# A change to a kernel

A Trainium2 kernel in raw Bass. Each change is traced through the code before it is run; then its result is given, and at the end why.

## The inputs

The reference program's inputs, by name, type and shape:

~~~text
x: float32 [16, 128, 512]
ctx_2048: float32 [16, 128, 512]
L0_attn_Wq: float32 [512, 512]
L0_attn_Wk: float32 [512, 128]
L0_attn_Wv: float32 [512, 128]
L0_attn_Wo: float32 [512, 512]
L0_attn_b_out: float32 [512]
L0_xattn_Wq: float32 [128, 128]
L0_xattn_bq: float32 [128]
L0_xattn_Wk: float32 [128, 128]
L0_xattn_bk: float32 [128]
L0_xattn_Wv: float32 [128, 128]
L0_xattn_bv: float32 [128]
L0_xattn_Wo: float32 [128, 128]
L0_xattn_bo: float32 [128]
L0_ffn_ln1_w: float32 [512]
L0_ffn_ln2_w: float32 [512]
L0_ffn_Wq: float32 [512, 512]
L0_ffn_Wk: float32 [512, 512]
L0_ffn_Wv: float32 [512, 512]
L0_ffn_Wo: float32 [512, 512]
L0_ffn_A: float32 [512, 16]
L0_ffn_B: float32 [16, 2048]
L0_ffn_W_in_base: float32 [2048, 512]
L0_ffn_W_up_base: float32 [2048, 512]
L0_ffn_W_down: float32 [512, 2048]
L1_attn_Wq: float32 [512, 512]
L1_attn_Wk: float32 [512, 512]
L1_attn_Wv: float32 [512, 512]
L1_attn_Wo: float32 [512, 512]
L1_attn_gamma: float32 [32]
L1_attn_beta: float32 [32]
L1_ffn_router_w: float32 [64, 512]
L1_ffn_router_bias: float32 [64]
L1_ffn_gate_w: float32 [64, 128, 512]
L1_ffn_up_w: float32 [64, 128, 512]
L1_ffn_down_w: float32 [64, 512, 128]
L1_ffn_sh_gate_w: float32 [2, 512, 512]
L1_ffn_sh_up_w: float32 [2, 512, 512]
L1_ffn_sh_down_w: float32 [2, 512, 512]
~~~

## The kernel

This version passes the check below. Parts that the changes do not touch are left out, as marked.

~~~python
import concourse.bass as bass
from concourse import mybir
from contextlib import ExitStack
F32 = mybir.dt.float32
BF16 = mybir.dt.bfloat16
F32R = mybir.dt.float32r
U32 = mybir.dt.uint32
ACT = mybir.ActivationFunctionType
ALU = mybir.AluOpType
AX = mybir.AxisListType
P = 128
B = 16
# ... lines 13 to 16 left out
class Phase:
    def __init__(self, nc):
        self.nc, self.ctx, self.sems = nc, ExitStack(), []
# ... lines 20 to 27 left out
    def sb(self, name, shape, dt=F32):
        return self.ctx.enter_context(self.nc.sbuf_tensor(name, shape, dt))
    def ps(self, name, shape, dt=F32):
        return self.ctx.enter_context(self.nc.psum_tensor(name, shape, dt))
    def sb_at(self, name, shape, dt, offset):
        return self.nc.alloc_sbuf_tensor_at(name, shape, dt, offset=FIRST_BYTE + offset)
    def ps_shared(self, shapes):
        with ExitStack() as ctx:
            return [ctx.enter_context(self.nc.psum_tensor(name, shape, F32)) for name, shape in shapes]
# ... lines 37 to 45 left out
def cross_attention(nc, tag, H, x_in, q_stack, k_stack, v_rows, x_out, half_d, dt, wo_d=None, bo_d=None, place=None, earlier=None):
    C = P // H
    L = 512
# ... lines 49 to 68 left out
    BANKS = 3
# ... lines 70 to 76 left out
    with Phase(nc) as ph:
        sem, sb = ph.sem, ph.sb
# ... lines 79 to 83 left out
        s1_ps, st_ps, o_ps = ph.ps_shared([(f"{tag}_s1", [P, 2, 2, L]), (f"{tag}_st", [P, BANKS, L]), (f"{tag}_o", [P, L])])
# ... lines 85 to 266 left out
        x_new = sb(f"{tag}_x_new", [P, 2, L])
# ... lines 268 to 272 left out
        with block:
# ... lines 274 to 387 left out
            def _(act):
# ... lines 389 to 395 left out
                def copy_o(it, j):
# ... lines 397 to 403 left out
                    nc.scalar.activation(o_raw[:, n % 4, :], o_ps[:, :], ACT.Copy).then_inc(o_copied, 1)
# ... lines 405 to 416 left out
            def _(dve):
# ... lines 418 to 431 left out
                def layer_norm(b, step):
# ... lines 433 to 439 left out
                    if step == 2:
                        dve.wait_ge(ln_step, b * 3 + 2)
                        nc.vector.tensor_scalar(var_eps[:, :], mv[:, 1:2], LN_EPS, None, ALU.add).then_inc(ln_step, 1)
# ... lines 443 to 477 left out
            def _(pool):
                pool.wait_ge(const_ld, 16 * NCONST)
                def gather_o(it, jb):
# ... lines 481 to 486 left out
                    pool.dma_start(sums[:, :], o_dram[bass.ds(b, 1), :, :, :].rearrange(
                        "o g (h r) (k w) -> (o g h) r k w", r=SR, w=QW)[:, C, :, :]).then_inc(sums_moved, 16)
# ... lines 489 to 491 left out
                    pool.dma_start(o_all[:, :], o_dram[bass.ds(b, 1), :, :, :].rearrange(
                        "o g (h r) t -> (o g h) r t", r=SR)[:, 0:C, :]).then_inc(o_moved, 16)
# ... lines 494 to 503 left out
                def normalize(b, i, rnd):
# ... lines 505 to 512 left out
                    if not PROJ:
# ... lines 514 to 517 left out
                        nc.gpsimd.tensor_tensor(y[:, :], o_norm[:, :], x_res[:, i % 2, :], ALU.add).then_inc(y_done, 1)
# ... lines 519 to 522 left out
                def store_x(b, i):
                    pool.wait_ge(x_done, b + 1)
                    pool.sem_inc(passed_pool, 1)
                    pool.dma_start(x_out[bass.ds(b, 1), :, :].rearrange("o p t -> p (o t)"),
                                   x_new[:, i % 2, :]).then_inc(x_stored, 16)
# ... lines 528 to 578 left out
def gate_attention(nc, tag, x_in, h_t_out, mod_out, wq_d, wk_d, wv_d, wo_d, a_d, ln_d, ident_d, half_d,
                   ident_bf_d, mask_d, mask_t_d):
    R = 16
    SCALE = HD ** -0.5
    N = 4 * P
    AHEAD = 5
    BLOCKS = 2 * DK
    with Phase(nc) as ph:
        sem, sb = ph.sem, ph.sb
# ... lines 588 to 622 left out
        proj_ps = ph.ps(f"{tag}_proj", [P, 2, D])
        sc_ps = ph.ps(f"{tag}_sc", [P, NJ, D])
        o_ps = ph.ps(f"{tag}_o", [P, D])
        misc_ps = ph.ps(f"{tag}_misc", [P, D])
# ... lines 627 to 644 left out
        def wait_x1_free(eng, n):
            if n >= 8:
                eng.wait_ge(qk_full, BLOCKS * ((n - 8) // 4 + 1))
                eng.wait_ge(v_full, n - 7)
        with nc.Block() as block:
# ... lines 650 to 702 left out
            def _(pe):
# ... lines 704 to 729 left out
                def project_first(c):
                    if c >= B:
                        return
                    if c >= AHEAD:
                        pe.wait_ge(v_done, c - 4)
# ... lines 735 to 745 left out
                def project_v(n):
# ... lines 747 to 749 left out
                    else:
                        pe.wait_ge(v_done, n)
# ... lines 752 to 759 left out
                def scores(b):
                    if b % 4 == 0:
                        pe.wait_ge(qk_done, BLOCKS * (b // 4 + 1))
# ... lines 763 to 796 left out
                def values(b):
                    pe.wait_ge(v_done, b + 1)
# ... lines 799 to 857 left out
            def _(act):
# ... lines 859 to 874 left out
                def weights_hi(which):
                    act.wait_ge(w_ld[which], 16)
                    nc.scalar.activation(w_hi[:, which, :, :], w_raw[:, which % 2, :, :], ACT.Copy).then_inc(w_hi_done, 1)
                def take_qk(k):
# ... lines 879 to 882 left out
                    nc.scalar.activation((q_t, k_t)[which][:, g % 2, f, :], proj_ps[:, k % 2, :], ACT.Copy,
                                         scale=(SCALE, 1.0)[which]).then_inc(qk_done, 1)
                def take_v(n):
# ... lines 886 to 888 left out
                    nc.scalar.activation(v[:, n % 2, :], proj_ps[:, 0, :], ACT.Copy).then_inc(v_done, 1)
# ... lines 890 to 895 left out
                def tanh(b):
# ... lines 897 to 899 left out
                    nc.scalar.activation(mod[:, b % 2, :], misc_ps[0:R, 0:P], ACT.Tanh).then_inc(mod_done, 1)
# ... lines 901 to 920 left out
                nc.scalar.activation(wo_a[:, :, :].rearrange("p f r -> p (f r)"), misc_ps[:, 0:DK * R], ACT.Copy
# ... lines 922 to 940 left out
            def _(dve):
# ... lines 942 to 944 left out
                def mean(n):
# ... lines 946 to 948 left out
                    nc.vector.tensor_scalar(mean_eps[:, :], sumsq[:, :], 1.0 / D, RMS_EPS, ALU.mult, ALU.add
# ... lines 950 to 954 left out
                def take_x(n):
                    dve.wait_ge(tr_full, n + 1)
                    src = proj_ps[:, 1, :].rearrange("p (f t) -> p f t", f=DK)
# ... lines 958 to 994 left out
                def normalize(b):
# ... lines 996 to 998 left out
                    nc.vector.reciprocal(recip[:, :], misc_ps[:, :]).then_inc(recip_done, 1)
# ... lines 1000 to 1002 left out
                    nc.vector.tensor_tensor(o_norm[:, :], o_ps[:, :], recip[:, :], ALU.mult).then_inc(o_normed, 1)
# ... lines 1004 to 1045 left out
def grouped_attention(nc, tag, x_in, x_t_in, x_out, wq_d, wk_d, wv_d, wo_d, bo_d, cos_d, sin_d, parity_d,
                      ident_d, half_d, ident_bf_d, mask_d, mask_t_d, ctx_in, next_w, next_bias_d, next_v_bias_d, next_cos_d,
                      next_sin_d, q_stack, k_stack, v_rows, head):
    KV, C, I = 8, 16, 4
    N = 4 * P
    BLOCKS = I + 1
    QUERY, KEY = slice(0, N), slice(N, N + P)
    RAWS = 3
    AT_FIRST = BLOCKS + 2
    SWAP = [c - c % 16 + (c % 16 + 8) % 16 for c in range(32)]
    with Phase(nc) as ph:
        sem, sb = ph.sem, ph.sb
# ... lines 1058 to 1061 left out
        x_t = sb(f"{tag}_x_t", [P, 2, DK, N])
# ... lines 1063 to 1096 left out
        x_new = sb(f"{tag}_x_new", [P, 2, D])
        next_wq, next_wk, next_wv = [sb(f"{tag}_next_w{n}", [P, P]) for n in "qkv"]
        next_bias = sb(f"{tag}_next_bias", [P, 2])
        q_bias = sb(f"{tag}_q_bias", [P, 1])
        next_v_bias = sb(f"{tag}_next_v_bias", [P, D])
        next_cos = sb(f"{tag}_next_cos", [P, N])
        next_sin = sb(f"{tag}_next_sin", [P, N])
        ctx = sb(f"{tag}_ctx", [P, 2, D])
        whole = sb(f"{tag}_whole", [P, 2, N])
# ... lines 1106 to 1112 stand in the diff
        w_ld = [sem(f"{tag}_w_ld{i}") for i in range(4)]
        xt_ld = [sem(f"{tag}_xt_ld{i}") for i in range(8)]
        res_ld = [sem(f"{tag}_res_ld{i}") for i in range(2)]
        x_stored = [sem(f"{tag}_x_stored{i}") for i in range(2)]
        ctx_ld = [sem(f"{tag}_ctx_ld{i}") for i in range(2)]
        high_done, low_done, part_stored = [[sem(f"{tag}_{n}{i}") for i in "qk"]
                                            for n in ("high_done", "low_done", "part_stored")]
        next_v_stored = sem(f"{tag}_next_v_stored")
        names = ("zeroed set_done w_hi_done w_lo_done x_hi_done x_lo_first x_lo_done qk_full raw_done swapped cos_done "
                 "sin_done rope_done pad_done v_full v_done s1_full max_done mT_full m_step m_ld st_full exp_done o_full "
                 "sums_full recip_done o_normed proj_full x_biased y_done ln_step rstd_done x_done "
                 "q_bias_done next_v_full next_v_done").split()
        (zeroed, set_done, w_hi_done, w_lo_done, x_hi_done, x_lo_first, x_lo_done, qk_full, raw_done, swapped, cos_done,
         sin_done, rope_done, pad_done, v_full, v_done, s1_full, max_done, mT_full, m_step, m_ld, st_full, exp_done, o_full,
         sums_full, recip_done, o_normed, proj_full, x_biased, y_done, ln_step, rstd_done, x_done,
         q_bias_done, next_v_full, next_v_done) = [
             sem(f"{tag}_{n}") for n in names]
        consts = [(cos, cos_d[:, KEY]), (sin, sin_d[:, KEY]), (parity, parity_d), (ident, ident_d),
                  (ident_bf, ident_bf_d), (mask, mask_d), (mask_t, mask_t_d), (minus_half, half_d), (bo, bo_d),
                  (next_bias, next_bias_d), (next_wq, next_w[0]), (next_wk, next_w[1]), (next_wv, next_w[2]),
                  (next_v_bias, next_v_bias_d), (next_cos, next_cos_d[:, N:2 * N]), (next_sin, next_sin_d[:, N:2 * N])]
        NCONST = len(consts)
        def tokens(n):
            return slice(n % 4 * P, (n % 4 + 1) * P)
# ... lines 1137 to 1144 stand in the diff
                return []
            return [[BLOCKS * g, BLOCKS * g + 1], [BLOCKS * g + 2], [BLOCKS * g + 3], [BLOCKS * g + 4]][r]
        def values_of(step):
            return step // 4 + 1 if step % 4 == 2 and step < 12 else 0
        place, count = {}, 0
        for k in range(AT_FIRST):
            place[0, k] = k
            count += 1
        for b in range(B + 3):
            blocks = blocks_of(b + 1)
            turns = [(1, b - 3)] * (b >= 3) + [(2, b)] * (b < B) + [(0, k) for k in blocks]
            for n, turned in enumerate(turns):
                place[turned] = count + n
# ... lines 1158 to 1163 stand in the diff
        with nc.Block() as block:
            @block.sync
            def _(sp):
                def load(n):
                    if n >= 8:
                        sp.wait_ge(x_hi_done, n - 7)
                        sp.wait_ge(x_lo_first, n - 7)
                        sp.wait_ge(v_full, (n - 8) // 4 + 1)
                    sp.dma_start(x_t[:, n // 4 % 2, :, tokens(n)], x_t_in[n, :, :, :]).then_inc(xt_ld[n % 8], 16)
# ... lines 1173 to 1183 left out
                def store(b):
                    sp.wait_ge(x_done, b + 1)
                    sp.dma_start(x_out[b, :, :], x_new[:, b % 2, :]).then_inc(x_stored[b % 2], 16)
                def load_ctx(n):
                    if n >= 2:
                        sp.wait_ge(next_v_full, n - 1)
                    sp.dma_start(ctx[:, n % 2, :], ctx_in[n, :, :]).then_inc(ctx_ld[n % 2], 16)
                def store_part(stack, which, n):
                    sp.wait_ge(low_done[which], n + 1)
                    for p in range(2):
                        sp.dma_start(stack_block(stack, n, p, C), part[:, which, p, :].bitcast(F32)
                                     ).then_inc(part_stored[which], 16)
                def store_v(n):
                    sp.wait_ge(next_v_done, n + 1)
                    sp.dma_start(v_rows[n, :, :].rearrange("(k p) c -> p k c", p=P),
                                 next_v[:, :].rearrange("p (k c) -> p k c", c=P)).then_inc(next_v_stored, 16)
# ... lines 1200 to 1216 left out
                for b in range(B):
# ... lines 1218 to 1232 left out
                    if b == B - 5:
                        sp.wait_ge(qk_full, at(0, 4 * BLOCKS - 1) + 1)
# ... lines 1235 to 1255 left out
            def _(pe):
                def project(k):
                    g = k // BLOCKS
                    if k % BLOCKS == 0:
                        pe.wait_ge(x_hi_done, 4 * (g + 1))
                        if g < 2:
                            pe.wait_ge(x_lo_first, 4 * (g + 1))
                        else:
                            pe.wait_ge(x_lo_done, 4 * (g - 1))
                    if g == 0:
# ... lines 1266 to 1317 stand in the diff
                def scores(b, half):
                    if b % 4 == 0:
                        pe.wait_ge(rope_done, at(0, BLOCKS * (b // 4) + 2 + 2 * half) + 1)
                        pe.wait_ge(pad_done, 2 * (b // 4 + 1))
                    for j in range(4):
                        if half == 1:
                            pe.wait_ge(max_done, 8 * b + j + 1)
                        elif b > 0:
# ... lines 1326 to 1341 left out
                def scores_t(b, half):
                    for j in range(4):
                        if half == 1:
                            pe.wait_ge(exp_done, 8 * b + j + 1)
                        elif j == 0:
# ... lines 1347 to 1362 left out
                def values(b):
                    pe.wait_ge(v_done, 2 * (b // 4 + 1))
                    if b > 0:
                        pe.wait_ge(o_normed, b)
                    for half in range(2):
                        pe.wait_ge(exp_done, 8 * b + 4 * half + 4)
                        for j in range(4):
                            mm = nc.tensor.matmul(o_ps[32 * j:32 * j + 32, :], v_pad[:, b // 4 % 2, b % 4, 2 * j + half, :],
# ... lines 1371 to 1373 left out
                def sums(b):
                    if b > 0:
                        pe.wait_ge(y_done, b)
                    for half in range(2):
                        for j in range(4):
                            mm = nc.tensor.matmul(misc_ps[32 * j:32 * j + 32, :], ones_pad[:, half, :],
# ... lines 1380 to 1382 left out
                def project_o(b, half):
# ... lines 1384 to 1387 left out
                    for i in (2 * half, 2 * half + 1):
                        mm = nc.tensor.matmul(misc_ps[:, :], o_norm[:, i * P:(i + 1) * P], wo[:, i, :],
# ... lines 1390 to 1393 left out
                for k in range(1, BLOCKS):
# ... lines 1395 to 1398 left out
                first, second = blocks_of(0)
# ... lines 1400 to 1404 left out
                for b in range(B):
                    blocks = blocks_of(b + 1)
# ... lines 1407 to 1416 left out
                    if values_of(b + 1):
                        project_v(values_of(b + 1))
                    for k in blocks[:-1]:
# ... lines 1420 to 1423 left out
                    for k in blocks[-1:]:
# ... lines 1425 to 1441 left out
            def _(act):
                def x_high(n):
                    act.wait_ge(xt_ld[n % 8], 16 * (n // 8 + 1))
                    wait_x_free(act, n)
                    nc.scalar.activation(x_hi[:, n // 4 % 2, :, tokens(n)], x_t[:, n // 4 % 2, :, tokens(n)], ACT.Copy
                                         ).then_inc(x_hi_done, 1)
                def weights_high(k):
                    act.wait_ge(w_ld[min(k, 1)], 16)
                    nc.scalar.activation(w_hi[:, :, columns(k)], w_raw[:, :, columns(k)], ACT.Copy).then_inc(w_hi_done, 1)
                def take(kind, n):
                    s = at(kind, n)
                    act.wait_ge(qk_full, s + 1)
                    if s >= RAWS:
                        act.wait_ge(swapped, s - RAWS + 1)
# ... lines 1456 to 1467 stand in the diff
                    if n > 0:
                        act.wait_ge(part_stored[kind - 1], 32 * n)
                    nc.scalar.activation(part[:, kind - 1, 0, :], whole[:, kind - 1, :], ACT.Copy
                                         ).then_inc(high_done[kind - 1], 1)
                def pad_k(g):
                    act.wait_ge(rope_done, at(0, BLOCKS * g) + 1)
# ... lines 1474 to 1477 left out
                    for half in range(2):
                        nc.scalar.activation(k_pad[:, g % 2, half, :], k_rope[:, :], ACT.Copy, scale=parity[:, half:half + 1]
                                             ).then_inc(pad_done, 1)
                def take_v(g):
                    act.wait_ge(v_full, g + 1)
                    if g < 2:
                        act.wait_ge(zeroed, g + 1)
                    else:
                        act.wait_ge(o_full, 4 * (g - 1))
# ... lines 1487 to 1493 stand in the diff
                        act.wait_ge(st_full, 8 * b + 4 * half + j + 1)
                        if b > 0:
                            act.wait_ge(sums_full, b)
                        nc.scalar.activation(probs[:, half, j, :], sc_ps[:, j, :], ACT.Exp).then_inc(exp_done, 1)
                weights_high(0)
                for n in range(4):
                    x_high(n)
                for k in range(1, BLOCKS):
                    weights_high(k)
                for k in range(BLOCKS):
# ... lines 1504 to 1511 left out
                for k in blocks_of(0):
                    take(0, k)
                for b in range(B):
                    blocks = blocks_of(b + 1)
# ... lines 1516 to 1522 left out
                    if values_of(b + 1):
                        take_v(values_of(b + 1))
                    for k in blocks[:-1]:
# ... lines 1526 to 1528 left out
                    for k in blocks[-1:]:
# ... lines 1530 to 1541 left out
            def _(dve):
                nc.vector.memset(ones_r[:, :].bitcast(F32), 1.0).then_inc(set_done, 1)
                for half in range(2):
                    nc.vector.memset(ones_pad[:, half, C * half:C * half + C], 1.0).then_inc(set_done, 1)
                    nc.vector.memset(ones_pad[:, half, C - C * half:2 * C - C * half], 0.0).then_inc(set_done, 1)
                def x_low(n):
                    dve.wait_ge(x_hi_done, n + 1)
                    nc.vector.tensor_tensor(x_lo[:, n // 4, :, tokens(n)], x_t[:, n // 4, :, tokens(n)],
                                            x_hi[:, n // 4, :, tokens(n)], ALU.subtract).then_inc(x_lo_first, 1)
                def weights_low(k):
                    dve.wait_ge(w_hi_done, k + 1)
                    nc.vector.tensor_tensor(w_lo[:, :, columns(k)], w_raw[:, :, columns(k)], w_hi[:, :, columns(k)],
                                            ALU.subtract).then_inc(w_lo_done, 1)
                def times_sin(kind, n):
                    s = at(kind, n)
                    out = turned_s[:, s % 2, :]
                    dve.wait_ge(raw_done, s + 1)
# ... lines 1559 to 1562 left out
                    if kind == 0:
                        nc.vector.tensor_tensor(out.rearrange("p (n t) -> p n t", n=4),
                                                out.rearrange("p (n t) -> p n t", n=4),
                                                sin[:, :].rearrange("p (o t) -> p o t", o=1).to_broadcast([P, 4, P]),
                                                ALU.mult).then_inc(sin_done, 1)
                    else:
                        nc.vector.tensor_tensor(out, out, next_sin[:, :], ALU.mult).then_inc(sin_done, 1)
                def add_v_bias(n):
# ... lines 1571 to 1577 stand in the diff
                    for j in range(4):
                        dve.wait_ge(s1_full, 8 * b + 4 * half + j + 1)
                        out = maxes[:, b % 2, 8 * j:8 * j + 8].rearrange("p (h i) -> p i h", h=2)
                        nc.vector.tensor_reduce(out[:, 2 * half:2 * half + 2, :],
                                                sc_ps[:, j, :].rearrange("p (i h s) -> p i h s", i=2, h=2), AX.X, ALU.max
                                                ).then_inc(max_done, 1)
# ... lines 1584 to 1592 left out
                def normalize(b):
# ... lines 1594 to 1596 left out
                    nc.vector.reciprocal(recip[:, :], misc_ps[:, :]).then_inc(recip_done, 1)
# ... lines 1598 to 1601 left out
                    nc.vector.tensor_tensor(o_norm[:, :], o_ps[:, :], recip[:, :], ALU.mult).then_inc(o_normed, 1)
                def residual(b):
# ... lines 1604 to 1607 left out
                    nc.vector.tensor_tensor(y[:, :], misc_ps[:, :], x_bias[:, :], ALU.add).then_inc(y_done, 1)
                def moments(b):
# ... lines 1610 to 1614 left out
                    nc.vector.tensor_scalar(var_eps[:, :], mv[:, 1:2], LN_EPS, None, ALU.add).then_inc(ln_step, 1)
                def finish_norm(b):
                    dve.wait_ge(rstd_done, b + 1)
                    if b >= 2:
                        dve.wait_ge(x_stored[b % 2], b // 2 * 16)
                        dve.wait_ge(qk_full, at(1, b - 2) + 1)
                    nc.vector.tensor_scalar(x_new[:, b % 2, :], y[:, :], mv[:, 0:1], rstd[:, 0:1],
# ... lines 1622 to 1625 left out
                for k in range(1, BLOCKS):
                    weights_low(k)
                dve.wait_ge(const_ld, 16 * NCONST)
                for k in range(BLOCKS):
# ... lines 1630 to 1632 left out
                first, second = blocks_of(0)
                nc.vector.tensor_scalar(q_bias[:, :], next_bias[:, 0:1], 0.25, None, ALU.mult).then_inc(q_bias_done, 1)
# ... lines 1635 to 1639 left out
                for b in range(B):
                    blocks = blocks_of(b + 1)
# ... lines 1642 to 1654 left out
                    for k in blocks[:-1]:
# ... lines 1656 to 1658 left out
                    for k in blocks[-1:]:
# ... lines 1660 to 1676 left out
            def _(pool):
# ... lines 1678 to 1680 left out
                def times_cos(kind, n):
                    s = at(kind, n)
                    pool.wait_ge(raw_done, s + 1)
                    if s >= 2:
                        pool.wait_ge(rope_done, s - 1)
                    if kind == 0:
# ... lines 1687 to 1693 left out
                def rotate(kind, n):
                    s = at(kind, n)
                    pool.wait_ge(cos_done, s + 1)
                    pool.wait_ge(sin_done, s + 1)
                    g, m = n // BLOCKS, n % BLOCKS
                    if kind > 0:
                        if n > 0:
                            pool.wait_ge(low_done[kind - 1], n)
                        out = whole[:, kind - 1, :]
                    elif m == 0:
# ... lines 1704 to 1710 left out
                    nc.gpsimd.tensor_tensor(out, turned_c[:, s % 2, :], turned_s[:, s % 2, :], ALU.add
                                            ).then_inc(rope_done, 1)
                def low(kind, n):
                    pool.wait_ge(high_done[kind - 1], n + 1)
                    nc.gpsimd.tensor_tensor(part[:, kind - 1, 1, :], whole[:, kind - 1, :], part[:, kind - 1, 0, :],
                                            ALU.subtract).then_inc(low_done[kind - 1], 1)
                def x_low(n):
                    pool.wait_ge(x_hi_done, n + 1)
                    wait_x_free(pool, n)
                    nc.gpsimd.tensor_tensor(x_lo[:, n // 4 % 2, :, tokens(n)], x_t[:, n // 4 % 2, :, tokens(n)],
                                            x_hi[:, n // 4 % 2, :, tokens(n)], ALU.subtract).then_inc(x_lo_done, 1)
                def add_bias(b):
# ... lines 1723 to 1725 left out
                    nc.gpsimd.tensor_tensor(x_bias[:, :], x_res[:, b % 2, :], bo[:, :], ALU.add).then_inc(x_biased, 1)
# ... lines 1727 to 1729 left out
                for k in range(BLOCKS):
# ... lines 1731 to 1733 left out
                rotate(0, BLOCKS - 1)
                for k in blocks_of(0):
# ... lines 1736 to 1739 left out
                for b in range(B):
                    blocks = blocks_of(b + 1)
                    for k in late:
                        rotate(0, k)
                    late = blocks[-1:]
# ... lines 1745 to 1754 left out
                    for k in blocks[:-1]:
# ... lines 1756 to 1765 left out
                    if b == B - 5:
                        pool.wait_ge(qk_full, at(0, 4 * BLOCKS - 1) + 1)
# ... lines 1768 to 1781 left out
def squared_attention(nc, tag, x_in, x_out, wq_d, wk_d, wv_d, wo_d, gamma_d, beta_d, beta_col_d, ident_d, keep_t_d,
                      eps_sum_d, head_of_d, half_d, q_parts, q_scale, q_heads, head):
    N = 4 * P
    AHEAD = 5
    BLOCKS = 2 * DK
    NG = DK * HEADS
    with Phase(nc) as ph:
        sem, sb = ph.sem, ph.sb
# ... lines 1790 to 1798 left out
        bias = sb(f"{tag}_bias", [P, 1])
# ... lines 1800 to 1825 left out
        x_new = sb(f"{tag}_x_new", [P, 2, D])
# ... lines 1827 to 1830 left out
        proj_ps = ph.ps(f"{tag}_proj", [P, 2, D])
        o_ps = ph.ps(f"{tag}_o", [P, D])
        misc_ps = ph.ps(f"{tag}_misc", [P, D])
# ... lines 1834 to 1856 left out
        def wait_x_free(eng, n):
            if n >= 8:
                eng.wait_ge(qk_full, BLOCKS * ((n - 8) // 4 + 1))
                eng.wait_ge(v_full, n - 7)
        with nc.Block() as block:
            @block.sync
            def _(sp):
# ... lines 1864 to 1871 left out
                def store(n):
                    sp.wait_ge(x_done, n + 1)
                    sp.dma_start(x_out[n, :, :], x_new[:, n % 2, :]).then_inc(x_stored[n % 2], 16)
# ... lines 1875 to 1923 left out
            def _(pe):
# ... lines 1925 to 1950 left out
                def project_first(c):
                    if c >= B:
                        return
                    if c >= AHEAD:
                        pe.wait_ge(v_done, c - 4)
# ... lines 1956 to 1966 left out
                def project_v(n):
# ... lines 1968 to 1970 left out
                    else:
                        pe.wait_ge(v_done, n)
# ... lines 1973 to 1988 left out
                def scores(b):
                    if b % 4 == 0:
                        pe.wait_ge(qk_done, BLOCKS * (b // 4 + 1))
# ... lines 1992 to 2002 left out
                def values(b):
                    pe.wait_ge(v_done, b + 1)
# ... lines 2005 to 2078 left out
            def _(act):
# ... lines 2080 to 2085 left out
                def weights_hi(which):
# ... lines 2087 to 2090 left out
                    nc.scalar.activation(w_hi[:, which, :, :], w_raw[:, which % 2, :, :], ACT.Copy).then_inc(w_hi_done, 1)
                def take_qk(k):
# ... lines 2093 to 2098 left out
                    nc.scalar.activation((q_t, k_t)[which][:, g % 2, f, :], proj_ps[:, k % 2, :], ACT.Identity,
                                         bias=bias[:, 0:1]).then_inc(qk_done, 1)
                def key_squares(b):
                    if b % 4 == 0:
                        act.wait_ge(qk_done, BLOCKS * (b // 4 + 1))
# ... lines 2104 to 2165 left out
            def _(dve):
                def mean_of_beta():
                    dve.wait_ge(const_ld, 16 * NCONST)
                    nc.vector.tensor_reduce(beta_mean[:, :], beta[:, :], AX.X, ALU.add).then_inc(mean_done, 1)
                    dve.wait_ge(mean_done, 1)
                    nc.vector.scalar_tensor_tensor(out=bias[:, :], in0=beta_mean[:, :], scalar=-1.0 / HD,
                                                   in1=beta_col[:, :], op0=ALU.mult, op1=ALU.add).then_inc(bias_done, 1)
                def fold(which, between):
# ... lines 2174 to 2182 left out
                    nc.vector.tensor_reduce(group_sum[:, 0, :], w, AX.X, ALU.add).then_inc(fold_step, 1)
# ... lines 2184 to 2202 left out
                def invert_variance(b):
# ... lines 2204 to 2209 left out
                    if b >= 3:
                        dve.wait_ge(sums_full, b - 2)
                        dve.wait_ge(v_done, b - 2)
                    nc.vector.reciprocal(k_inv[:, b % 3, :], k_var[:, :]).then_inc(inv_done, 1)
                def take_v(b):
# ... lines 2215 to 2218 left out
                    nc.vector.tensor_tensor(v[:, b % 2, :].rearrange("p (h c) -> p h c", c=HD),
# ... lines 2220 to 2222 left out
                                            ALU.mult).then_inc(v_done, 1)
                def normalize(b):
# ... lines 2225 to 2236 left out
                    nc.vector.tensor_tensor(o_norm[:, b % 2, :], o_ps[:, :], recip[:, :], ALU.mult).then_inc(o_normed, 1)
                def layer_norm(b):
# ... lines 2239 to 2242 left out
                    nc.vector.tensor_tensor(y[:, :], out_bank(b), x_res[:, b % 2, :], ALU.add).then_inc(y_done, 1)
# ... lines 2244 to 2248 left out
                    nc.vector.tensor_scalar(var_eps[:, :], mv[:, 1:2], LN_EPS, None, ALU.add).then_inc(ln_step, 1)
# ... lines 2250 to 2347 left out
def feed_forward(nc, tag, NF, h_t_in, x_in, x_out, w_in_d, w_up_d, w_down_d, half_d, mod_in=None, a_d=None,
# ... lines 2349 to 2353 left out
    N = TOK * P
    with Phase(nc) as ph:
        sem, sb = ph.sem, ph.sb
# ... lines 2357 to 2374 left out
        x_new = sb(f"{tag}_x_new", [P, 2, D])
# ... lines 2376 to 2382 left out
        if SPLIT:
            ctx = sb(f"{tag}_ctx", [P, D])
# ... lines 2385 to 2416 left out
        def wait_weights_free(eng, n):
# ... lines 2418 to 2420 left out
            if f == NF - 1:
                eng.wait_ge(out_full, (g + 1) * TOK)
            else:
                eng.wait_ge(down_done, g * (NF - 1) + f + 1)
        with nc.Block() as block:
            @block.sync
            def _(sp):
# ... lines 2428 to 2449 left out
                def body(g, i):
# ... lines 2451 to 2455 left out
                    for t in range(TOK):
                        sp.wait_ge(x_done, g * TOK + t + 1)
                        sp.dma_start(x_out[bass.ds(g * TOK + t, 1), :, :].rearrange("o p t -> p (o t)"),
                                     x_new[:, t % 2, :]).then_inc(stored[t % 2], 16)
# ... lines 2460 to 2470 left out
            def _(pe):
# ... lines 2472 to 2478 left out
                def project(bank, which, n, i, more):
                    last = (w_hi, h_lo)
# ... lines 2481 to 2538 left out
            def _(act):
# ... lines 2540 to 2575 left out
                if MOD:
                    act.wait_ge(const_ld, CONSTS)
                    nc.scalar.activation(b_st[:, :], b_raw[:, :], ACT.Copy).then_inc(b_hi_done, 1)
                def body(n, g, f):
                    if MOD and f == 0:
                        act.wait_ge(ha_taken, g + 1)
                        nc.scalar.activation(mod_st[:, :], mod_h[:, :], ACT.Copy).then_inc(mod_hi_done, 1)
# ... lines 2583 to 2604 left out
            def _(dve):
# ... lines 2606 to 2616 left out
                def normalize(g, t):
# ... lines 2618 to 2624 left out
                    nc.vector.tensor_scalar(var_eps[:, :], mv[:, 1:2], LN_EPS, None, ALU.add).then_inc(ln_step, 1)
# ... lines 2626 to 2680 left out
            def _(pool):
# ... lines 2682 to 2686 left out
                def split(b):
# ... lines 2688 to 2691 left out
                    nc.gpsimd.tensor_copy(parts[:, 0, :], ctx[:, :]).then_inc(split_step, 1)
                    pool.wait_ge(split_step, 4 * b + 1)
                    nc.gpsimd.tensor_tensor(rest[:, :], ctx[:, :], parts[:, 0, :], ALU.subtract).then_inc(split_step, 1)
# ... lines 2695 to 2715 left out
def mixture(nc, tag, x_in, out, y_mid, y_rows, rw_d, rbias_d, ident_d, before_d, ones_d, iota_d, lane_d,
# ... lines 2717 to 2724 left out
    N = TOK * P
    x_rows = x_in.rearrange("b t d -> (b t) d")
    with Phase(nc) as ph:
        sem, sb = ph.sem, ph.sb
# ... lines 2729 to 2748 left out
        x_new = sb(f"{tag}_x_new", [P, 2, D])
# ... lines 2750 to 2785 left out
        with nc.sbuf_tensor(f"{tag}_h_early", [P, GROUPS // 2, 2, TOK * DK * P], F32R) as h_early:
# ... lines 2787 to 2844 left out
        def wait_weights_free(eng, n):
# ... lines 2846 to 2848 left out
            if f == NF - 1:
                eng.wait_ge(out_full, (g + 1) * TOK)
            else:
                eng.wait_ge(down_done, g * (NF - 1) + f + 1)
        with nc.Block() as block:
            @block.sync
            def _(sp):
# ... lines 2856 to 2871 left out
                def store_out(n):
                    sp.wait_ge(x_done, n + 1)
                    sp.dma_start(tile_of(out, n), x_new[:, n % 2, :]).then_inc(stored[n % 2], 16)
# ... lines 2875 to 3082 left out
            def _(act):
# ... lines 3084 to 3097 left out
                def take_x_t(b):
# ... lines 3099 to 3102 left out
                    nc.scalar.activation(y[:, b % TOK, :], tile_bank(b), ACT.Copy).then_inc(x_t_done, 1)
                    nc.scalar.activation(part(b // TOK, 0)[:, (b % TOK) * D:(b % TOK + 1) * D], tile_bank(b),
                                         ACT.Copy).then_inc(h_hi_done, 1)
# ... lines 3106 to 3114 left out
                def take_count(n):
                    for j, bank in enumerate((gate_ps, up_ps)):
                        act.wait_ge(count_full, j + 1)
                        nc.scalar.activation(route[:, 1024 + j * D:1024 + (j + 1) * D], bank[:, (n + 1) % 2, :],
                                             ACT.Copy).then_inc(count_taken, 1)
# ... lines 3120 to 3125 left out
                act.dma_start(y_rows[SLOTS:SLOTS + 1, :], x_new[0:1, 0, :]).then_inc(zero_stored, 16)
                def finish(n, a):
# ... lines 3128 to 3132 left out
                    nc.scalar.activation(x_new[:, n % 2, :], a, ACT.Identity, bias=shift[:, n % 2:n % 2 + 1],
                                         scale=rstd[:, n % 2:n % 2 + 1]).then_inc(x_done, 1)
# ... lines 3135 to 3142 left out
                for n in range(STEPS):
                    if n == FIRST:
                        for m in range(PAIRS):
# ... lines 3146 to 3148 left out
                            nc.scalar.activation(e_x_t[m % 2], e_t_bank(m).rearrange("p (k t) -> p k t", k=DK),
                                                 ACT.Copy).then_inc(ex_t_done, 1)
# ... lines 3151 to 3179 left out
            def _(dve):
# ... lines 3181 to 3238 left out
                def prefix_counts():
# ... lines 3240 to 3245 left out
                    while reach < B:
                        last = reach * 2 >= B
# ... lines 3248 to 3250 left out
                        nc.vector.tensor_tensor(prefix[:, 1 - cur, reach:B, :], prefix[:, cur, reach:B, :],
                                                prefix[:, cur, 0:B - reach, :], ALU.add).then_inc(signal, 1)
# ... lines 3253 to 3261 left out
                def slots():
# ... lines 3263 to 3268 left out
                    nc.vector.tensor_scalar(read_slot[:, :], slot[:, :, :].rearrange("p b k -> p (b k)"), float(SLOTS),
                                            None, ALU.add).then_inc(slots_ready, 1)
# ... lines 3271 to 3293 left out
                def take_tokens(n):
# ... lines 3295 to 3297 left out
                    nc.vector.tensor_tensor(e_token[0:CAP, :], gate_ps[0:CAP, (n + 1) % 2, 0:E:2], base_part[:, 0:E:2],
                                            ALU.add).then_inc(table_even, 1)
                    nc.vector.tensor_tensor(odd_token[:, :], gate_ps[0:CAP, (n + 1) % 2, 1:E:2], base_part[:, 1:E:2],
                                            ALU.add).then_inc(table_odd, 1)
# ... lines 3302 to 3327 left out
                def take_output(n):
# ... lines 3329 to 3336 left out
                    nc.vector.tensor_tensor(y[:, t, :], out_ps[:, t, :], x[:, t, :], ALU.add).then_inc(y_done, 1)
# ... lines 3338 to 3344 left out
                def statistics(n, a):
# ... lines 3346 to 3352 left out
                    nc.vector.tensor_scalar(var_eps[:, i:i + 1], mv[:, i, 1:2], LN_EPS, None, ALU.add).then_inc(ln_step, 1)
# ... lines 3354 to 3440 left out
            def _(pool):
# ... lines 3442 to 3458 left out
                nc.gpsimd.memset(x_new[0:1, 0, :], 0.0).then_inc(zero_row_set, 1)
# ... lines 3460 to 3514 left out
def kernel(**inputs):
# ... lines 3516 to 3587 left out
    for name, value in a.items():
        value = np.ascontiguousarray(value)
        arrays[f"in_{name}"] = value
        aps[name] = nc.dram_tensor(f"in_{name}", value.shape, _mybir.dt.from_np(value.dtype),
                                   kind="ExternalInput").ap()
# ... lines 3593 to 3595 left out
~~~

## The check

Each version is built for the chip and then run in the instruction-level simulator with its race detector on. The run must end, and the outputs must be finite and agree with the reference within bounds. A version can fail by a data race, a semaphore race, a deadlock, NaN or inf, wrong values, a read of memory that it has not written, or a refusal by the build. The simulator fills memory that was never written with NaN and refuses most reads of bytes that still belong to an earlier tile. The race detector takes semaphore waits and drains, with what follows from them, as order. Queue order serves between TensorE's matmuls and transposes, except in the row-tile case below; on another engine it does not order a compute instruction's write after an earlier compute instruction's read, whatever the distance. It also counts as data races, when nothing orders them, two engines on one PSUM bank and 32-partition quadrant, reads included; two matmuls from different row tiles of one tiling mode into one bank and quadrant; and two Pool instructions in which different Q7 cores both read or both write the same 16 partitions, the cores being counted from each operand's start partition. A wait on an engine's compute instruction covers its earlier compute instructions. Most reads of SBUF or PSUM bytes last written under another tensor's name are refused, padding included.

## Change 1, to the kernel above

~~~diff
--- before.py
+++ after.py
@@ -1106,7 +1106,7 @@
         part = sb(f"{tag}_part", [P, 2, 2, N], F32R)
         next_v = sb(f"{tag}_next_v", [P, D])
         sc_ps = ph.ps(f"{tag}_sc", [P, 4, N])
-        proj_ps = ph.ps(f"{tag}_proj", [P, N])
+        proj_ps = ph.ps(f"{tag}_proj", [P, 2, N])
         o_ps = ph.ps(f"{tag}_o", [P, N])
         misc_ps = ph.ps(f"{tag}_misc", [P, N])
         const_ld = sem(f"{tag}_const_ld")
@@ -1137,8 +1137,6 @@
         def columns(k):
             m = k % BLOCKS
             return KEY if m == 0 else slice((m - 1) * P, m * P)
-        def first_bank(k):
-            return (proj_ps, o_ps, misc_ps)[k % 3] if k < BLOCKS else proj_ps
         def blocks_of(step):
             g, r = step // 4 + 1, step % 4
             if g > 3:
@@ -1158,6 +1156,30 @@
             count += len(turns)
         def at(kind, n):
             return place[kind, n]
+        BLOCK, KEY_OF, NEXT_V, QUERY_OF, VALUES = range(5)
+        order = [(BLOCK, k) for k in range(BLOCKS)] + [(VALUES, 0)] + [(BLOCK, k) for k in blocks_of(0)]
+        for b in range(B):
+            blocks = blocks_of(b + 1)
+            order += [(KEY_OF, b), (NEXT_V, b)] + [(VALUES, values_of(b + 1))] * (values_of(b + 1) > 0)
+            order += [(BLOCK, k) for k in blocks] + [(QUERY_OF, b - 2)] * (b >= 2)
+        order += [(QUERY_OF, B - 2), (QUERY_OF, B - 1)]
+        turn_of = {use: n for n, use in enumerate(order)}
+        def bank(kind, n):
+            if kind == BLOCK and n < BLOCKS:
+                return (proj_ps[:, 0, :], proj_ps[:, 1, :], o_ps[:, :], misc_ps[:, :], proj_ps[:, 0, :])[n]
+            return proj_ps[:, turn_of[kind, n] % 2, :]
+        def wait_bank(eng, kind, n):
+            last = turn_of[kind, n] - 2
+            if last < BLOCKS:
+                eng.wait_ge(raw_done, 2 if (kind, n) == (VALUES, 0) else BLOCKS)
+                return
+            kind, n = order[last]
+            if kind == VALUES:
+                eng.wait_ge(v_done, 2 * (n + 1))
+            elif kind == NEXT_V:
+                eng.wait_ge(next_v_done, n + 1)
+            else:
+                eng.wait_ge(raw_done, at((0, 2, None, 1)[kind], n) + 1)
         def wait_x_free(eng, n):
             if n >= 8:
                 eng.wait_ge(qk_full, at(0, BLOCKS * ((n - 8) // 4 + 1) - 1) + 1)
@@ -1266,52 +1288,40 @@
                         pe.wait_ge(w_hi_done, k + 1)
                         pe.wait_ge(w_lo_done, k + 1)
                     if k < BLOCKS:
-                        if k >= 3:
-                            pe.wait_ge(raw_done, k - 2)
+                        if k == 4:
+                            pe.wait_ge(raw_done, 1)
                     else:
-                        pe.wait_ge(raw_done, at(0, k))
-                        pe.wait_ge(v_done, 2 * ((k + 2) // BLOCKS))
-                        if k >= AT_FIRST:
-                            pe.wait_ge(next_v_done, next(b for b in range(B) if k in blocks_of(b + 1)) + 1)
+                        wait_bank(pe, BLOCK, k)
                     for t, (w, a) in enumerate(((w_hi, x_hi), (w_lo, x_hi), (w_hi, x_lo))):
                         for dk in range(DK):
-                            mm = nc.tensor.matmul(first_bank(k)[:, :], w[:, dk, columns(k)], a[:, g % 2, dk, :],
+                            mm = nc.tensor.matmul(bank(BLOCK, k), w[:, dk, columns(k)], a[:, g % 2, dk, :],
                                                   start=(t == 0 and dk == 0), stop=(t == 2 and dk == DK - 1))
                     mm.then_inc(qk_full, 1)
                 def project_key(n):
-                    pe.wait_ge(raw_done, at(1, n - 3) + 1 if n >= 3 else at(2, n))
-                    if n > 0:
-                        pe.wait_ge(next_v_done, n)
-                    pe.wait_ge(v_done, 2 * min((n + 6) // 4, 4))
+                    wait_bank(pe, KEY_OF, n)
                     pe.wait_ge(ctx_ld[n % 2], 16 * (n // 2 + 1))
-                    nc.tensor.matmul(proj_ps[:, :], next_wk[:, :], ctx[:, n % 2, :], start=True, stop=True
+                    nc.tensor.matmul(bank(KEY_OF, n), next_wk[:, :], ctx[:, n % 2, :], start=True, stop=True
                                      ).then_inc(qk_full, 1)
                 def project_query(n):
-                    pe.wait_ge(raw_done, at(1, n))
-                    pe.wait_ge(next_v_done, min(n + 3, B))
-                    pe.wait_ge(v_done, 2 * min((n + 9) // 4, 4))
+                    wait_bank(pe, QUERY_OF, n)
                     pe.wait_ge(x_done, n + 1)
-                    nc.tensor.matmul(proj_ps[:, :], next_wq[:, :], x_new[:, n % 2, :], start=True, stop=True
+                    nc.tensor.matmul(bank(QUERY_OF, n), next_wq[:, :], x_new[:, n % 2, :], start=True, stop=True
                                      ).then_inc(qk_full, 1)
                 def project_next_v(n):
-                    pe.wait_ge(raw_done, at(2, n) + 1)
+                    wait_bank(pe, NEXT_V, n)
                     for i in range(4):
-                        mm = nc.tensor.matmul(proj_ps[:, i * P:(i + 1) * P], ctx[:, n % 2, i * P:(i + 1) * P], next_wv[:, :],
+                        mm = nc.tensor.matmul(bank(NEXT_V, n)[:, i * P:(i + 1) * P], ctx[:, n % 2, i * P:(i + 1) * P], next_wv[:, :],
                                               start=True, stop=True, skip_group_check=True)
                     mm.then_inc(next_v_full, 1)
                 def project_v(g):
                     if g == 0:
                         pe.wait_ge(w_ld[2], 16)
-                        pe.wait_ge(raw_done, 4)
-                    else:
-                        pe.wait_ge(raw_done, at(2, 4 * g - 3) + 1)
-                        pe.wait_ge(next_v_done, 4 * g - 2)
-                        pe.wait_ge(v_done, 2 * g)
+                    wait_bank(pe, VALUES, g)
                     for n in range(4):
                         pe.wait_ge(xt_ld[g % 2 * 4 + n], 16 * (g // 2 + 1))
                     for n in range(4):
                         for dk in range(DK):
-                            mm = nc.tensor.matmul(proj_ps[:, n * P:(n + 1) * P], x_t[:, g % 2, dk, n * P:(n + 1) * P],
+                            mm = nc.tensor.matmul(bank(VALUES, g)[:, n * P:(n + 1) * P], x_t[:, g % 2, dk, n * P:(n + 1) * P],
                                                   wv[:, dk, :], start=(dk == 0), stop=(dk == DK - 1),
                                                   skip_group_check=True)
                     mm.then_inc(v_full, 1)
@@ -1456,12 +1466,12 @@
                         act.wait_ge(cos_done, s - RAWS + 1)
                     out = raw[:, s % RAWS, :]
                     if kind == 0:
-                        op = nc.scalar.activation(out, first_bank(n)[:, :], ACT.Copy, scale=1.0 if n % BLOCKS == 0 else 0.25)
+                        op = nc.scalar.activation(out, bank(BLOCK, n), ACT.Copy, scale=1.0 if n % BLOCKS == 0 else 0.25)
                     elif kind == 1:
                         act.wait_ge(q_bias_done, 1)
-                        op = nc.scalar.activation(out, proj_ps[:, :], ACT.Identity, bias=q_bias[:, 0:1], scale=0.25)
+                        op = nc.scalar.activation(out, bank(QUERY_OF, n), ACT.Identity, bias=q_bias[:, 0:1], scale=0.25)
                     else:
-                        op = nc.scalar.activation(out, proj_ps[:, :], ACT.Identity, bias=next_bias[:, 1:2])
+                        op = nc.scalar.activation(out, bank(KEY_OF, n), ACT.Identity, bias=next_bias[:, 1:2])
                     op.then_inc(raw_done, 1)
                 def high(kind, n):
                     act.wait_ge(rope_done, at(kind, n) + 1)
@@ -1487,7 +1497,7 @@
                     for half in range(2):
                         nc.scalar.activation(
                             v_pad[:, g % 2, :, half:KV:2, C * half:C * half + C],
-                            proj_ps[:, :].rearrange("p (n h a c) -> p n h a c", n=4, a=2, c=C)[:, :, :, half, :], ACT.Copy
+                            bank(VALUES, g).rearrange("p (n h a c) -> p n h a c", n=4, a=2, c=C)[:, :, :, half, :], ACT.Copy
                         ).then_inc(v_done, 1)
                 def exps(b, half):
                     for j in range(4):
@@ -1571,7 +1581,7 @@
                     dve.wait_ge(next_v_full, n + 1)
                     if n > 0:
                         dve.wait_ge(next_v_stored, 16 * n)
-                    nc.vector.tensor_tensor(next_v[:, :], proj_ps[:, :], next_v_bias[:, :], ALU.add).then_inc(next_v_done, 1)
+                    nc.vector.tensor_tensor(next_v[:, :], bank(NEXT_V, n), next_v_bias[:, :], ALU.add).then_inc(next_v_done, 1)
                 def row_max(b, half):
                     if b >= 2:
                         dve.wait_ge(mT_full, b - 1)
~~~

### Trace

1. The diff, in its order.
 - `proj_ps` goes from `[P, N]` to `[P, 2, N]`: PSUM, one more bank.
 - `first_bank` is removed.
 - `order`, `turn_of`, `bank` and `wait_bank` are added; they use `raw_done`, `v_done`, `next_v_done` and `at`.
 - PE `project`: blocks 0 to 4 get other banks, the wait for k = 4 becomes `raw_done` 1, and later k call `wait_bank`.
 - PE `project_key`, `project_query`, `project_next_v`, `project_v`: old waits on `raw_done`, `v_done`, `next_v_done` go and `wait_bank` comes.
 - ACT `take` and `take_v`, DVE `add_v_bias`: the source is now `bank(...)`.

2. PSUM space. N = 512 fp32 is 2 KiB, one bank. `sc_ps` takes 4, `proj_ps` 2, `o_ps` 1, `misc_ps` 1, which makes 8, the number of banks per partition that the Trainium skill's PSUM page gives. Each `proj_ps[:, i, :]` is exactly one bank, so no matmul output straddles two. No other PSUM tensor is printed in this phase.

3. The table `order`. BLOCKS = 5 and `blocks_of(0)` = [5, 6]. Turns 0–4 are blocks 0–4, 5 is VALUES 0, 6 and 7 are blocks 5 and 6. b=0: KEY 0 (8), NEXT_V 0 (9), block 7 (10). b=1: KEY 1 (11), NEXT_V 1 (12), VALUES 1 (13), block 8 (14). b=2: KEY 2 (15), NEXT_V 2 (16), block 9 (17), QUERY 0 (18). b=3: KEY 3 (19), NEXT_V 3 (20), blocks 10 and 11 (21, 22), QUERY 1 (23). The tail is KEY 15, NEXT_V 15, QUERY 13, QUERY 14, QUERY 15. `values_of` yields 1, 2, 3 at steps 2, 6, 10 only, so no key of `turn_of` occurs twice, and every use has one.

4. Does the PE issue in this order? Some loop lines are left out, but the removed waits fix it, since from VALUES 0 on the earlier version ran through one bank. Old `project_next_v(n)` waited `at(2, n) + 1`, so it follows the key. Old `project_v(g)` waited `next_v_done` 4g-2, so VALUES 1 follows NEXT_V 1. Block 8 waited `v_done` 2*((8+2)//5) = 4, so it follows VALUES 1. Blocks from 7 waited for that step's NEXT_V. `project_query(n)` waited `raw_done` `at(1, n)` and `next_v_done` n+3, so QUERY 0 follows block 9 and NEXT_V 2. `project_key(3)` waited `at(1, 0) + 1`, so it follows QUERY 0. The table is the issue order.

5. First turns of `wait_bank`. VALUES 0: turn 5, bank 1, last = 3. The value 3 names block 3, which sits in `misc_ps`; is the wait right? The previous user of `proj_ps[:, 1, :]` is block 1, and the special case waits `raw_done` 2. `at(0, 1)` = 1, so 2 means block 1 was read. Block 5: turn 6, bank 0, last = 4; block 4 sits in bank 0 and `raw_done` 5 covers its read. Block 6: bank 1, last = 5, VALUES 0, `v_done` 2, which both halves of `take_v(0)` must reach. KEY 0: bank 0, last = 6, block 5, `raw_done` 6.

6. Blocks 0 to 4 go to proj 0, proj 1, o, misc, proj 0. Only k = 4 reuses a bank, and `raw_done` 1 says block 0 was taken (`at(0, 0)` = 0). Blocks 2 and 3 open `o_ps` and `misc_ps` with no earlier user in this phase, so dropping k = 3's wait loses nothing.

7. A middle trip. VALUES 1: turn 13, bank 1, last = 11, KEY 1, `raw_done` `at(2, 1) + 1`. Block 8: turn 14, bank 0, last = 12, NEXT_V 1, `next_v_done` 2. KEY 2: turn 15, last = 13, `v_done` 4. QUERY 0: turn 18, bank 0, last = 16, NEXT_V 2, `next_v_done` 3. The tuple `(0, 2, None, 1)` maps BLOCK to 0, KEY_OF to 2, QUERY_OF to 1, matching `turns`; NEXT_V and VALUES branch off earlier. The last: QUERY 14 waits for NEXT_V 15 (`next_v_done` 16) and QUERY 15 for QUERY 13. Each matches the bank's prior reader.

8. Do consumers still wait for the right producer? `take` waits `qk_full` s+1 with s = `at`; the PE increments `qk_full` over blocks, keys and queries in the sequence that `place` counts, blocks 0–6, then query b-3, key b, blocks. The tensor engine page of the Trainium skill states that matmuls complete in program order, so the count identifies the matmul. `take_v` waits `v_full` g+1, `add_v_bias` waits `next_v_full` n+1.

9. Now `misc_ps` and `o_ps`. Formerly `misc_ps` held block 2 and `o_ps` blocks 1 and 4; now `misc_ps` holds block 3 and `o_ps` block 2. Does the first attention write land before ACT has read block 3? `project(5)` already makes the PE wait for `raw_done` 5, and it stands in front of the `for b in range(B)` loop. In addition `values(0)` waits `exp_done` 4, and `scores(0, 1)` waits `rope_done` 5, which through `times_cos` needs `raw_done` 5. Both banks are free by then.

10. Can two engines meet in one bank? While ACT reads bank 0, the PE may write bank 1, and DVE may read a NEXT_V bank while ACT reads the other. Turns t and t+1 never share a bank, and t+2 waits for t's reader. Different banks do not collide by the PSUM page. The several `start=True` chunks in one bank of `project_next_v` are single matmuls, and in `project_v` each group finishes before the next clears bits.

11. What else did the removed waits protect? `ctx` is reloaded after `next_v_full` n-1, behind the key on the same PE. `x_new` is rewritten after `qk_full` `at(1, b-2) + 1`. `x_t`, `x_hi` and `x_lo` wait on `qk_full` and `v_full`. `raw` slots are guarded in `take` by `swapped` and `cos_done`; `next_v` by `next_v_stored`; `project_v` keeps its `xt_ld` waits, and load n waits `v_full`. None rested on the removed lines.

12. Deadlock. Every new wait is implied by one the PE had at the same place: VALUES 0 goes from `raw_done` 4 to 2, block 4 from 2 to 1, others from all earlier turns to the turn two back. The issue order of no engine changes, so no new cycle forms.

13. Operands. `bank` returns 2-D `[P, N]` slices; slicing by `i * P` and the `"p (n h a c)"` rearrange act on them as on `proj_ps[:, :]`. ACT and DVE may read PSUM; DVE's add has one PSUM input, the other is `next_v_bias` in SBUF. The new names clash with none printed (`KEY` and `QUERY` stay slices).

14. The riskiest access is the early VALUES 0 write into bank 1, closed by `eng.wait_ge(raw_done, 2 if (kind, n) == (VALUES, 0) else BLOCKS)`. Nothing found fails, and the full eight banks just fit. The forecast is a pass; what remains is an unprinted user of `proj_ps` or an unprinted PSUM tensor.

Verdict before the run: it passes the check (chance of passing: 91 in 100).

### Result

The version passed the check. It also gave the right result on a Trainium2 chip.

## Why change 1 passed

A near version deadlocked:

~~~text
DeadlockException: Deadlock detected!
simulate(): machine quiescent with 6 timeline(s) still parked — deadlock:
  Core 0: ACT waits for PE, PE waits for ACT.
  Core 0: ACT is stuck at I-2594 (EventSemaphore, just before kernel.py:1498): a0_v_full (Sem189) is 0 and must be >= 1. PE I-585 (Matmult, kernel.py:1324) would add 1, but comes 17 instructions after I-568, where PE is stuck; 3 more instructions would add to it.
  Core 0: PE is stuck at I-568 (EventSemaphore, just before kernel.py:1324): a0_raw_done (Sem183) is 4 and must be >= 5. ACT I-2602 (Activation, kernel.py:1469) would add 1, but comes 5 instructions after I-2594, where ACT is stuck; 47 more instructions would add to it.
[cut]
~~~

From that version to this one:

~~~diff
--- before.py
+++ after.py
@@ -1172,5 +1172,5 @@
             last = turn_of[kind, n] - 2
             if last < BLOCKS:
-                eng.wait_ge(raw_done, BLOCKS)
+                eng.wait_ge(raw_done, 2 if (kind, n) == (VALUES, 0) else BLOCKS)
                 return
             kind, n = order[last]
~~~

The special value in `wait_bank` had to be high enough for the bank and low enough for ACT's program order. `bank` puts `(VALUES, 0)`, turn 5, in `proj_ps[:, 1, :]`. Its last user is block 1, since blocks 2 and 3 go to `o_ps` and `misc_ps` and block 4 to bank 0. `raw_done` 2 therefore covers the only pending read.

A wait for 5 would also order that read, but cannot be met. In the near version, with `eng.wait_ge(raw_done, BLOCKS)`, PE is parked at I-568 with `raw_done` 4. The missing increment, ACT's I-2602, comes 5 instructions after I-2594, where ACT waits for `a0_v_full` to reach 1. I-585 would raise that, 17 instructions after I-568. So ACT runs `take_v(0)` before the fifth take, and PE must issue `project_v(0)` on at most four. The old line `pe.wait_ge(raw_done, 4)` respected this; `2 if (kind, n) == (VALUES, 0) else BLOCKS` does too.

From turn 6 on, each use waits for the reader two turns back, which is the same bank. The rule, from the code and the message: a wait may count only increments that the other engine can make before it needs one that this engine makes only after that wait.

The trace in hindsight. Step 5 closed the race for `(VALUES, 0)`, and step 12 the hang, by noting that `raw_done` went from 4 to 2 and that each new wait is implied by an old one. It did not say why 5 would hang.

Step 10 is false in "t+2 waits for t's reader" for the first turns: turn 5 waits for `raw_done` 2, block 1's, while turn 3's reader would need 4; turn 4 waits for 1, turn 0's. The banks of those turns differ, so the conclusion stands.

Step 9 puts `project(5)` ahead of the loop from left-out lines. The simulator pass does not show where `project(5)` stands, but it reports no race on `o_ps` or `misc_ps` and no harm from the unprinted users feared in step 14. Step 1 is loose in "blocks 0 to 4 get other banks": block 0 stays in `proj_ps`, now as `proj_ps[:, 0, :]`, and only blocks 1 to 4 move, as step 6 lists them.

To carry over. When single-bank waits become per-bank waits from a general rule, check at the first uses both which read the bank needs finished and whether the awaited engine's increments come before its own wait for an increment that this engine makes only after the new wait.
